# A change to a kernel

A Trainium2 kernel in raw Bass. Each change is traced through the code before it is run; then its result is given, and at the end why.

## The inputs

The reference program's inputs, by name, type and shape:

~~~text
x: float32 [16, 512, 512]
ctx_1024: float32 [16, 512, 512]
mask_Bx1xSxS2_fk1: float32 [16, 1, 512, 512]
L0_xattn_Wq: float32 [512, 1024]
L0_xattn_bq: float32 [1024]
L0_xattn_Wk: float32 [512, 1024]
L0_xattn_bk: float32 [1024]
L0_xattn_Wv: float32 [512, 1024]
L0_xattn_bv: float32 [1024]
L0_xattn_Wo: float32 [1024, 512]
L0_xattn_bo: float32 [512]
L0_xattn_gamma: float32 [512]
L0_xattn_beta: float32 [512]
~~~

## The kernel

This version passes the check below.

~~~python
from contextlib import ExitStack
import concourse.bass as bass
from concourse import mybir
F32 = mybir.dt.float32
F32R = mybir.dt.float32r
ALU = mybir.AluOpType
ACT = mybir.ActivationFunctionType
P = 128
B, S, D = 16, 512, 512
H, DH = 16, 64
GROUPS = 2
GH = H // GROUPS
GW = GH * DH
PAIRS = GH // 2
QT, KT, DT = S // P, S // P, D // P
SCORE_SCALE = 1.0 / 8.0
LN_EPS = 1e-05
RAW_SLOTS = 4
NX = QT + KT
NSTAGED = NX + KT
DMA = 16
SCORE_BANKS, PT_BANKS, FREE_STAGES = 2, 2, 2
CTX_BANKS = 1
FILL_SCHEDULE = [
    (0, 1, "K", 2), (0, 3, "B", 0), (0, 4, "B", 1), (0, 5, "B", 2), (0, 6, "B", 3),
    (1, 1, "Q", 2),
    (2, 0, "K", 3), (2, 2, "Q", 3),
    (3, 0, "X", 0), (3, 1, "X", 1), (3, 2, "X", 2), (3, 3, "X", 3),
    (3, 4, "X", 4), (3, 5, "X", 5), (3, 6, "X", 6), (3, 7, "X", 7),
    (4, 1, "K", 0), (4, 4, "A", 0), (4, 6, "A", 1),
    (5, 0, "Q", 0), (5, 2, "A", 2), (5, 4, "A", 3),
    (6, 0, "K", 1), (6, 2, "Q", 1),
    (7, 4, "V", 0), (7, 5, "V", 1), (7, 6, "V", 2), (7, 7, "V", 3),
]
FILL_BANKS = 3
FILL_BANK = {(kind, k): n % FILL_BANKS for n, (_, _, kind, k) in enumerate(FILL_SCHEDULE)}
def is_ahead(kind, k):
    return kind in "XV" or (kind in "KQ" and k < 2)
def fills(slot, step, first, last):
    for s, t, kind, k in FILL_SCHEDULE:
        if (s, t) != (slot, step):
            continue
        if (kind == "B" and first) or (is_ahead(kind, k) and last):
            continue
        yield kind, k
def cross_attention(nc, x, c, mask, wq, bq, wk, bk, wv, bv, wo, bo, gamma, beta, out):
    ctx = ExitStack()
    with ctx:
        def sb(name, shape, dt=F32):
            return ctx.enter_context(nc.sbuf_tensor(name, shape, dt))
        def ps(name, shape):
            return ctx.enter_context(nc.psum_tensor(name, shape, F32))
        def sem(name):
            return ctx.enter_context(nc.semaphore(name))
        partial = nc.dram_tensor("partial", (B, S, D), F32, kind="Internal").ap()
        w_hi = {w: sb(f"w{w}_hi", [P, DT, GW], F32R) for w in "qkv"}
        w_lo = {w: sb(f"w{w}_lo", [P, DT, GW], F32R) for w in "qkv"}
        w_hi["o"] = sb("wo_hi", [P, PAIRS, D], F32R)
        w_lo["o"] = sb("wo_lo", [P, PAIRS, D], F32R)
        xT = {t: (sb(f"{t}T_hi", [P, DT, S], F32R), sb(f"{t}T_lo", [P, DT, S], F32R)) for t in "cx"}
        q_stack = sb("q_stack", [P, 2, 2, S], F32R)
        k_twice = sb("k_twice", [P, 2, 2, 2, S], F32R)
        v_sb = sb("v_sb", [P, KT, 2 * GW], F32R)
        mask_sb = sb("mask_sb", [P, QT, S])
        acc = sb("acc", [P, QT, D])
        raw = sb("raw", [P, RAW_SLOTS, D])
        stage = sb("stage", [P, 2, S])
        probs = sb("probs", [P, 2, QT, S])
        pT_hi = sb("pT_hi", [P, KT, S], F32R)
        pT_lo = sb("pT_lo", [P, KT, S], F32R)
        ctxT_hi = sb("ctxT_hi", [P, 2, S], F32R)
        ctxT_lo = sb("ctxT_lo", [P, 2, S], F32R)
        ctxT = sb("ctxT", [P, S])
        gamma_b, beta_b, bo_b = sb("gamma_b", [P, D]), sb("beta_b", [P, D]), sb("bo_b", [P, D])
        ident = sb("ident", [P, P])
        bias_col = {n: sb(f"b{n}_col", [P, GROUPS * PAIRS]) for n in "qkv"}
        row_max, neg_max = sb("row_max", [P, 2, QT]), sb("neg_max", [P, 2, QT])
        row_sum, inv_sum = sb("row_sum", [P, 2, QT]), sb("inv_sum", [P, 2, QT])
        stats, moments = sb("stats", [P, QT, 6]), sb("moments", [P, QT, 2])
        eps4, half4 = sb("eps4", [P, QT]), sb("half4", [P, QT])
        var_eps, rstd = sb("var_eps", [P, QT]), sb("rstd", [P, QT])
        score_ps = ps("score_ps", [P, SCORE_BANKS, S])
        pT_ps = ps("pT_ps", [P, PT_BANKS, S])
        ctx_ps = ps("ctx_ps", [P, S])
        fill_ps = ps("fill_ps", [P, FILL_BANKS, S])
        consts_in = sem("consts_in")
        consts_set = sem("consts_set")
        w_in = {w: sem(f"w_in_{w}") for w in "qkvo"}
        w_hi_done = sem("w_hi_done")
        w_split = sem("w_split")
        raw_in = [sem(f"raw_in{r}") for r in range(RAW_SLOTS)]
        mask_in = [sem(f"mask_in{q}") for q in range(QT)]
        acc_in = [sem(f"acc_in{q}") for q in range(QT)]
        stored = [sem(f"stored{q}") for q in range(QT)]
        x_ready = sem("x_ready")
        v_ready = sem("v_ready")
        staged = sem("staged")
        stage_hi = sem("stage_hi")
        stage_split = sem("stage_split")
        qk_ready = sem("qk_ready")
        qk_hi = sem("qk_hi")
        qk_lo = sem("qk_lo")
        k_dup = [[sem(f"k_dup{i}{a}") for a in "ab"] for i in range(2)]
        s_ready = sem("s_ready")
        masked = sem("masked")
        max_negated = sem("max_negated")
        exp_done = sem("exp_done")
        sum_inverted = sem("sum_inverted")
        p_ready = sem("p_ready")
        t_ready = sem("t_ready")
        pT_hi_done = sem("pT_hi_done")
        pT_split = sem("pT_split")
        pv_ready = sem("pv_ready")
        ctx_crossed = sem("ctx_crossed")
        ctx_added = sem("ctx_added")
        ctx_hi_done = sem("ctx_hi_done")
        ctx_split = sem("ctx_split")
        out_ready = sem("out_ready")
        acc_added = sem("acc_added")
        bo_added = sem("bo_added")
        stats_done = sem("stats_done")
        moments_done = sem("moments_done")
        eps_added = sem("eps_added")
        rstd_done = sem("rstd_done")
        centered = sem("centered")
        normed = sem("normed")
        waits_passed = sem("waits_passed")
        def staged_no(n, kind, k):
            return n * NSTAGED + (k if kind == "X" else NX + k) + 1
        def qk_no(n, kind, p):
            return n * 2 * PAIRS + 2 * p + (kind == "Q") + 1
        def out_no(n, kind, q):
            return n * 2 * QT + (q if kind == "A" else QT + q) + 1
        def fill_read(n, kind, k):
            if kind in "XV":
                return staged, staged_no(n, kind, k)
            if kind in "KQ":
                return qk_lo, qk_no(n, kind, k)
            return acc_added, out_no(n, kind, k)
        def batch_of(it, kind, k):
            if kind == "B":
                return it - 1
            return it + 1 if is_ahead(kind, k) else it
        def batches(eng, prologue, body, epilogue):
            for g in range(GROUPS):
                prologue(g)
                body(g, 0, True, False)
                with eng.Fori(1, B - 1) as b:
                    body(g, b, False, False)
                body(g, B - 1, False, True)
                epilogue(g)
        def wait_alone(eng, semaphore, value):
            eng.wait_ge(semaphore, value)
            if not isinstance(value, int):
                eng.sem_inc(waits_passed, 1)
        def head_at(it, h, last):
            if h < GH:
                return it, h
            return (None, None) if last else (it + 1, h - GH)
        def v_part(tile, lo):
            view = v_sb[:, tile, :].rearrange("p (j a e) -> p j a e", a=4, e=DH)
            return view[:, :, 1:3, :] if lo else view[:, :, 0:4:3, :]
        block = ctx.enter_context(nc.Block())
        @block.sync
        def _(sp):
            for n, vec in (("q", bq), ("k", bk), ("v", bv)):
                with nc.allow_non_contiguous_dma(reason="once, 1024 values to columns"):
                    sp.dma_start(bias_col[n][:, :], vec.rearrange("(j p) -> p j", p=P)).then_inc(consts_in, DMA)
            for dst, vec in ((gamma_b, gamma), (beta_b, beta), (bo_b, bo)):
                sp.dma_start(dst[:, :], vec.partition_broadcast(P)).then_inc(consts_in, DMA)
            def load_raw(n, b, j):
                if isinstance(n, int) and n * NX + j < RAW_SLOTS:
                    pass
                else:
                    sp.wait_ge(x_ready, n * NX + j - RAW_SLOTS + 1)
                src, t = (c, j) if j < KT else (x, j - KT)
                sp.dma_start(raw[:, j % RAW_SLOTS, :], src[b, t * P:(t + 1) * P, :]).then_inc(
                    raw_in[j % RAW_SLOTS], DMA)
            def load_mask(n, b, q):
                if not (isinstance(n, int) and n == 0):
                    sp.wait_ge(masked, (n * GH - 1) * QT + q + 1 + SCORE_BANKS)
                sp.dma_start(mask_sb[:, q, :], mask[b, 0, q * P:(q + 1) * P, :]).then_inc(mask_in[q], DMA)
            def load_acc(g, it, b, q):
                if not (isinstance(it, int) and it == 0):
                    sp.wait_ge(stored[q], it * DMA)
                src = (x, partial)[g]
                sp.dma_start(acc[:, q, :], src[b, q * P:(q + 1) * P, :]).then_inc(acc_in[q], DMA)
            def store(g, it, b, q):
                if g == 0:
                    sp.wait_ge(acc_added, out_no(it, "B", q))
                else:
                    sp.wait_ge(normed, (it - B) * QT + q + 1)
                dst = (partial, out)[g]
                sp.dma_start(dst[b, q * P:(q + 1) * P, :], acc[:, q, :]).then_inc(stored[q], DMA)
            def prologue(g):
                if g:
                    sp.wait_ge(out_ready, out_no(g * B - 1, "B", QT - 1))
                cols = slice(g * GW, (g + 1) * GW)
                for i, (w, mat) in enumerate((("q", wq), ("k", wk), ("v", wv), ("o", wo))):
                    if i >= 2:
                        sp.wait_ge(w_split, 4 * g + i - 1)
                    src = mat[cols, :].rearrange("(j p) n -> p j n", p=P) if w == "o" else \
                        mat[:, cols].rearrange("(j p) n -> p j n", p=P)
                    sp.dma_start(probs[:, i % 2, :, :], src).then_inc(w_in[w], DMA)
                    if i < 2:
                        for j in range(4 * i, 4 * i + 4):
                            if i == 0:
                                load_raw(g * B, 0, j)
                for j in range(RAW_SLOTS, NX):
                    load_raw(g * B, 0, j)
                for q in range(QT):
                    load_mask(g * B, 0, q)
            def body(g, b, first, last):
                it = b + g * B
                if not last:
                    for j in range(RAW_SLOTS):
                        load_raw(it + 1, b + 1, j)
                for q in range(QT):
                    if not first:
                        store(g, it - 1, b - 1, q)
                if g == 0:
                    for q in range(QT):
                        load_acc(g, it, b, q)
                if not last:
                    for j in range(RAW_SLOTS, NX):
                        load_raw(it + 1, b + 1, j)
                if g == 1:
                    for q in range(QT):
                        load_acc(g, it, b, q)
                if not last:
                    for q in range(QT):
                        load_mask(it + 1, b + 1, q)
            def epilogue(g):
                for q in range(QT):
                    store(g, g * B + B - 1, B - 1, q)
            batches(sp, prologue, body, epilogue)
            for q in range(QT):
                sp.wait_ge(stored[q], GROUPS * B * DMA)
        @block.tensor
        def _(pe):
            def three_products(bank, lhs, rhs, tiles, more=None):
                todo = [(a, r, t) for t in tiles for a, r in ((0, 0), (1, 0), (0, 1))]
                for n, (a, r, t) in enumerate(todo):
                    mm = nc.tensor.matmul(bank, lhs(a, t), rhs(r, t), start=(n == 0), stop=(n == len(todo) - 1))
                return mm
            def fill(n, kind, k, free):
                if free is not None:
                    pe.wait_ge(*free)
                bank = fill_ps[:, FILL_BANK[kind, k], :]
                if kind == "X":
                    pe.wait_ge(raw_in[k % RAW_SLOTS], (n * (NX // RAW_SLOTS) + k // RAW_SLOTS + 1) * DMA)
                    for t in range(DT):
                        mm = nc.tensor.transpose(bank[:, t * P:(t + 1) * P], raw[:, k % RAW_SLOTS, t * P:(t + 1) * P],
                                                 ident[:, :])
                    mm.then_inc(x_ready, 1)
                elif kind in "KQ":
                    if k == 0:
                        pe.wait_ge(stage_split, staged_no(n, "X", NX - 1 if kind == "Q" else KT - 1) + FREE_STAGES)
                    w = kind.lower()
                    act = xT["x" if kind == "Q" else "c"]
                    three_products(bank, lambda a, t: (w_hi, w_lo)[a][w][:, t, k * P:(k + 1) * P],
                                   lambda r, t: act[r][:, t, :], range(DT)).then_inc(qk_ready, 1)
                elif kind == "V":
                    three_products(bank, lambda a, t: xT["c"][a][:, t, k * P:(k + 1) * P],
                                   lambda r, t: (w_hi, w_lo)[r]["v"][:, t, :], range(DT)).then_inc(v_ready, 1)
                else:
                    pair0 = 0 if kind == "A" else 2
                    if k == 0:
                        pe.wait_ge(ctx_split, n * PAIRS + pair0 + 2)
                    three_products(bank, lambda a, t: (ctxT_hi, ctxT_lo)[a][:, t % 2, k * P:(k + 1) * P],
                                   lambda r, t: (w_hi, w_lo)[r]["o"][:, t, :], (pair0, pair0 + 1)).then_inc(out_ready, 1)
            def scores(n, h, q):
                par, ab = (h // 2) % 2, h % 2
                if q == 0:
                    pe.wait_ge(qk_lo, qk_no(n, "Q", h // 2))
                    pe.wait_ge(k_dup[par][ab], (n * 2 + h // 4 + 1) * DMA)
                pe.wait_ge(masked, (n * GH + h) * QT + q + 1)
                bank = score_ps[:, q % SCORE_BANKS, :]
                qs = q_stack[:, par, ab, q * P:(q + 1) * P]
                nc.tensor.matmul(bank, qs, k_twice[:, par, ab, 0, :], start=True, stop=False)
                nc.tensor.matmul(bank, qs, k_twice[:, par, ab, 1, :], start=False, stop=True).then_inc(s_ready, 1)
            def transposes(it, h, t):
                if t == 0:
                    pe.wait_ge(p_ready, (it * GH + h + 1) * QT)
                pe.wait_ge(pT_split, (it * GH + h) * KT + t + 1)
                for q in range(QT):
                    mm = nc.tensor.transpose(pT_ps[:, t % PT_BANKS, q * P:(q + 1) * P],
                                             probs[:, h % 2, q, t * P:(t + 1) * P], ident[:, :])
                mm.then_inc(t_ready, 1)
            def values(it, h, t):
                if h == 0 and t == 0:
                    pe.wait_ge(stage_split, staged_no(it, "V", KT - 1) + FREE_STAGES)
                if t == 0:
                    pe.wait_ge(ctx_added, it * GH + h + 1)
                pe.wait_ge(pT_split, (it * GH + h) * KT + t + 1 + PT_BANKS)
                v = v_sb[:, t, h * P:(h + 1) * P]
                nc.tensor.matmul(ctx_ps[:, :], v, pT_hi[:, t, :], start=(t == 0), stop=False)
                mm = nc.tensor.matmul(ctx_ps[:, :], v, pT_lo[:, t, :], start=False, stop=(t == KT - 1))
                if t == KT - 1:
                    mm.then_inc(pv_ready, 1)
            users = {}
            def prologue(g):
                n = g * B
                if g == 0:
                    pe.wait_ge(consts_set, 4)
                users.clear()
                for kind, k in [("X", j) for j in range(NX)] + [("K", 0), ("Q", 0), ("K", 1), ("Q", 1)] + \
                        [("V", t) for t in range(KT)]:
                    bank = FILL_BANK[kind, k]
                    free = users.get(bank)
                    if free is None and g:
                        free = (acc_added, out_no(n - 1, "B", QT - 1))
                    if (kind, k) == ("K", 0):
                        pe.wait_ge(w_split, 4 * g + 4)
                    fill(n, kind, k, free)
                    users[bank] = fill_read(n, kind, k)
                for h in range(2):
                    for q in range(QT):
                        scores(n, h, q)
            def body(g, b, first, last):
                it = b + g * B
                users.clear()
                users.update((FILL_BANK["V", t], fill_read(it, "V", t)) for t in range(KT))
                for slot in range(GH):
                    for step in range(8):
                        if step < 4:
                            transposes(it, slot, step)
                        else:
                            values(it, slot, step - 4)
                            n, h = head_at(it, slot + 2, last)
                            if n is not None:
                                scores(n, h, step - 4)
                        for kind, k in fills(slot, step, first, last):
                            n = batch_of(it, kind, k)
                            bank = FILL_BANK[kind, k]
                            fill(n, kind, k, users[bank])
                            users[bank] = fill_read(n, kind, k)
            def epilogue(g):
                it = g * B + B - 1
                for q in range(QT):
                    bank = FILL_BANK["B", q]
                    fill(it, "B", q, users[bank])
                    users[bank] = fill_read(it, "B", q)
            batches(pe, prologue, body, epilogue)
        @block.scalar
        def _(act):
            def evacuate(n, kind, k):
                bank = fill_ps[:, FILL_BANK[kind, k], :]
                if kind in "XV":
                    i = staged_no(n, kind, k)
                    act.wait_ge(*((x_ready, n * NX + k + 1) if kind == "X" else (v_ready, n * KT + k + 1)))
                    act.wait_ge(stage_split, i)
                    slot = (k if kind == "X" else NX + k) % 2
                    nc.scalar.activation(stage[:, slot, :], bank, ACT.Copy).then_inc(staged, 1)
                elif kind in "KQ":
                    act.wait_ge(qk_ready, qk_no(n, kind, k))
                    for ab, part in ((0, slice(0, DH)), (1, slice(DH, P))):
                        dst = k_twice[part, k % 2, ab, 0, :] if kind == "K" else q_stack[part, k % 2, ab, :]
                        last = nc.scalar.activation(dst, bank[part, :], ACT.Identity,
                                                    bias=bias_of(kind, n, k)[part, :])
                    last.then_inc(qk_hi, 1)
            group = [0]
            def bias_of(kind, n, k):
                col = group[0] * PAIRS + k
                return bias_col[kind.lower()][:, col:col + 1]
            def duplicate_keys(n, p):
                act.wait_ge(qk_lo, qk_no(n, "K", p))
                for ab, (a, z) in ((0, (slice(0, DH), slice(DH, P))), (1, (slice(DH, P), slice(0, DH)))):
                    act.dma_start(k_twice[z, p % 2, ab, :, :].bitcast(F32),
                                  k_twice[a, p % 2, ab, :, :].bitcast(F32)).then_inc(k_dup[p % 2][ab], DMA)
            def exponentials(n, h, half):
                act.wait_ge(max_negated, (n * GH + h) * 2 + half + 1)
                for q in (2 * half, 2 * half + 1):
                    nc.scalar.activation(probs[:, h % 2, q, :], probs[:, h % 2, q, :], ACT.Exp,
                                         bias=neg_max[:, h % 2, q:q + 1],
                                         accum_out=row_sum[:, h % 2, q:q + 1]).then_inc(exp_done, 1)
            def transposed_hi(it, h, t):
                act.wait_ge(t_ready, (it * GH + h) * KT + t + 1)
                nc.scalar.activation(pT_hi[:, t, :], pT_ps[:, t % PT_BANKS, :], ACT.Copy).then_inc(pT_hi_done, 1)
            def cross(it, h):
                act.wait_ge(pv_ready, it * GH + h + 1)
                if h % 2 == 0 and not (isinstance(it, int) and it == 0 and h == 0):
                    act.wait_ge(ctx_split, it * PAIRS + h // 2)
                dst, src = (slice(0, DH), slice(DH, P)) if h % 2 == 0 else (slice(DH, P), slice(0, DH))
                nc.scalar.activation(ctxT[dst, :], ctx_ps[src, :], ACT.Copy).then_inc(ctx_crossed, 1)
            def prologue(g):
                group[0] = g
                if g == 0:
                    act.wait_ge(consts_in, 6 * DMA)
                n = g * B
                for i, w in enumerate("qkvo"):
                    act.wait_ge(w_in[w], (g + 1) * DMA)
                    nc.scalar.activation(w_hi[w][:, :, :], probs[:, i % 2, :, :], ACT.Copy).then_inc(w_hi_done, 1)
                for j in range(NX):
                    evacuate(n, "X", j)
                for p in range(2):
                    evacuate(n, "K", p)
                    duplicate_keys(n, p)
                    evacuate(n, "Q", p)
                for t in range(KT):
                    evacuate(n, "V", t)
                exponentials(n, 0, 0)
                exponentials(n, 0, 1)
                exponentials(n, 1, 0)
            def body(g, b, first, last):
                it = b + g * B
                for slot in range(GH):
                    for step in range(8):
                        if step < 4:
                            transposed_hi(it, slot, step)
                        if step == 0 and slot > 0:
                            cross(it, slot - 1)
                        for at, ahead, half in ((1, 1, 1), (7, 2, 0)):
                            n, h = head_at(it, slot + ahead, last)
                            if step == at and n is not None:
                                exponentials(n, h, half)
                        for kind, k in fills(slot, step, first, last):
                            evacuate(batch_of(it, kind, k), kind, k)
                            if kind == "K":
                                duplicate_keys(batch_of(it, kind, k), k)
                cross(it, GH - 1)
            batches(act, prologue, body, lambda g: None)
        @block.vector
        def _(dve):
            nc.vector.sem_inc(masked, SCORE_BANKS)
            nc.vector.sem_inc(pT_split, PT_BANKS)
            nc.vector.sem_inc(ctx_added, CTX_BANKS)
            group = [0]
            def mask_and_max(n, h, q):
                if h == 0:
                    dve.wait_ge(mask_in[q], (n + 1) * DMA)
                wait_alone(dve, s_ready, (n * GH + h) * QT + q + 1)
                nc.vector.tensor_tensor_reduce(
                    out=probs[:, h % 2, q, :], in0=score_ps[:, q % SCORE_BANKS, :], in1=mask_sb[:, q, :],
                    scale=SCORE_SCALE, scalar=-3.0e38, op0=ALU.mult, op1=ALU.max,
                    accum_out=row_max[:, h % 2, q:q + 1]).then_inc(masked, 1)
            def invert_sums(n, h, half):
                dve.wait_ge(exp_done, (n * GH + h) * QT + 2 * half + 2)
                cols = slice(2 * half, 2 * half + 2)
                nc.vector.reciprocal(inv_sum[:, h % 2, cols], row_sum[:, h % 2, cols]).then_inc(sum_inverted, 1)
            def transposed_lo(it, h, t):
                dve.wait_ge(pT_hi_done, (it * GH + h) * KT + t + 1)
                nc.vector.tensor_tensor(pT_lo[:, t, :], pT_ps[:, t % PT_BANKS, :], pT_hi[:, t, :],
                                        ALU.subtract).then_inc(pT_split, 1)
            def add_context(it, h):
                dve.wait_ge(ctx_crossed, it * GH + h + 1)
                part = slice(0, DH) if h % 2 == 0 else slice(DH, P)
                col = group[0] * PAIRS + h // 2
                nc.vector.scalar_tensor_tensor(
                    out=ctxT[part, :], in0=ctx_ps[part, :], scalar=bias_col["v"][part, col:col + 1],
                    in1=ctxT[part, :], op0=ALU.add, op1=ALU.add).then_inc(ctx_added, 1)
            def evacuate(n, kind, k):
                bank = fill_ps[:, FILL_BANK[kind, k], :]
                if kind in "KQ":
                    dve.wait_ge(qk_hi, qk_no(n, kind, k))
                    col = group[0] * PAIRS + k
                    for ab, part, other in ((0, slice(0, DH), slice(DH, P)), (1, slice(DH, P), slice(0, DH))):
                        hi = k_twice[part, k % 2, ab, 0, :] if kind == "K" else q_stack[part, k % 2, ab, :]
                        lo = k_twice[part, k % 2, ab, 1, :] if kind == "K" else q_stack[other, k % 2, ab, :]
                        last = nc.vector.scalar_tensor_tensor(
                            out=lo, in0=bank[part, :], scalar=bias_col[kind.lower()][part, col:col + 1], in1=hi,
                            op0=ALU.add, op1=ALU.subtract)
                    last.then_inc(qk_lo, 1)
                elif kind in "AB":
                    dve.wait_ge(out_ready, out_no(n, kind, k))
                    if kind == "A":
                        dve.wait_ge(acc_in[k], (n + 1) * DMA)
                        if group[0] == 0:
                            dve.wait_ge(bo_added, n * QT + k + 1)
                    else:
                        dve.wait_ge(acc_added, out_no(n, "A", k))
                    nc.vector.tensor_tensor(acc[:, k, :], bank, acc[:, k, :], ALU.add).then_inc(acc_added, 1)
            def layer_norm(it, slot, step):
                n = it - B
                if slot == 1 and step < 4:
                    dve.wait_ge(acc_added, out_no(it, "B", step))
                    nc.vector.bn_stats(stats[:, step, :], acc[:, step, :]).then_inc(stats_done, 1)
                elif slot == 1:
                    q = step - 4
                    wait_alone(dve, stats_done, n * QT + q + 1)
                    nc.vector.bn_aggr(moments[:, q, :], stats[:, q, :]).then_inc(moments_done, 1)
                elif slot == 2 and step < 4:
                    dve.wait_ge(moments_done, (n + 1) * QT)
                    nc.vector.scalar_tensor_tensor(
                        out=acc[:, step, :], in0=acc[:, step, :], scalar=moments[:, step, 0:1], in1=gamma_b[:, :],
                        op0=ALU.subtract, op1=ALU.mult).then_inc(centered, 1)
                elif slot == 2:
                    q = step - 4
                    dve.wait_ge(rstd_done, n + 1)
                    dve.wait_ge(centered, n * QT + q + 1)
                    nc.vector.scalar_tensor_tensor(
                        out=acc[:, q, :], in0=acc[:, q, :], scalar=rstd[:, q:q + 1], in1=beta_b[:, :],
                        op0=ALU.mult, op1=ALU.add).then_inc(normed, 1)
            def prologue(g):
                group[0] = g
                if g == 0:
                    dve.wait_ge(consts_in, 6 * DMA)
                n = g * B
                for i, w in enumerate("qkvo"):
                    dve.wait_ge(w_hi_done, 4 * g + i + 1)
                    nc.vector.tensor_tensor(w_lo[w][:, :, :], probs[:, i % 2, :, :], w_hi[w][:, :, :],
                                            ALU.subtract).then_inc(w_split, 1)
                for p in range(2):
                    evacuate(n, "K", p)
                    evacuate(n, "Q", p)
                for h in range(2):
                    for q in range(QT):
                        mask_and_max(n, h, q)
                    if h == 0:
                        invert_sums(n, 0, 0)
                        invert_sums(n, 0, 1)
            def body(g, b, first, last):
                it = b + g * B
                for slot in range(GH):
                    for step in range(8):
                        if step < 4:
                            transposed_lo(it, slot, step)
                        elif head_at(it, slot + 2, last)[0] is not None:
                            mask_and_max(*head_at(it, slot + 2, last), step - 4)
                        if step == 1 and slot > 0:
                            add_context(it, slot - 1)
                        n, h = head_at(it, slot + 1, last)
                        if n is not None and step in (1, 3):
                            invert_sums(n, h, (step - 1) // 2)
                        for kind, k in fills(slot, step, first, last):
                            evacuate(batch_of(it, kind, k), kind, k)
                        if g == 1 and not first and slot in (1, 2):
                            layer_norm(it - 1, slot, step)
                add_context(it, GH - 1)
            def epilogue(g):
                it = g * B + B - 1
                for q in range(QT):
                    evacuate(it, "B", q)
                if g == 1:
                    for slot in (1, 2):
                        for step in range(8):
                            layer_norm(it, slot, step)
            batches(dve, prologue, body, epilogue)
        @block.gpsimd
        def _(pool):
            nc.gpsimd.sem_inc(stage_split, FREE_STAGES)
            nc.gpsimd.memset(ident[:, :], 0.0).then_inc(consts_set, 1)
            nc.gpsimd.memset(eps4[:, :], LN_EPS).then_inc(consts_set, 1)
            nc.gpsimd.memset(half4[:, :], -0.5).then_inc(consts_set, 1)
            pool.wait_ge(consts_set, 3)
            nc.gpsimd.affine_select(out=ident[:, :], in_=ident[:, :], compare_op=ALU.not_equal, fill=1.0, base=0,
                                    pattern=[[-1, P]], channel_multiplier=1).then_inc(consts_set, 1)
            def split_staged(n, kind, k):
                i = staged_no(n, kind, k)
                wait_alone(pool, staged, i)
                if kind == "X":
                    hi, lo = (z[:, :, (k % KT) * P:(k % KT + 1) * P] for z in xT["c" if k < KT else "x"])
                    src = stage[:, k % 2, :].rearrange("p (t s) -> p t s", t=DT)
                else:
                    hi, lo = v_part(k, False), v_part(k, True)
                    src = stage[:, (NX + k) % 2, :].rearrange("p (j a e) -> p j a e", a=2, e=DH)
                nc.gpsimd.tensor_scalar(hi, src, 1.0, 1.0, ALU.mult, ALU.mult).then_inc(stage_hi, 1)
                pool.wait_ge(stage_hi, i)
                nc.gpsimd.tensor_tensor(lo, src, hi, ALU.subtract).then_inc(stage_split, 1)
            def negate_max(n, h, half):
                wait_alone(pool, masked, (n * GH + h) * QT + 2 * half + 2 + SCORE_BANKS)
                cols = slice(2 * half, 2 * half + 2)
                nc.gpsimd.tensor_scalar(neg_max[:, h % 2, cols], row_max[:, h % 2, cols], -1.0, 1.0, ALU.mult,
                                        ALU.mult).then_inc(max_negated, 1)
            def normalize(n, h, half):
                wait_alone(pool, sum_inverted, (n * GH + h) * 2 + half + 1)
                for q in (2 * half, 2 * half + 1):
                    nc.gpsimd.tensor_scalar(probs[:, h % 2, q, :], probs[:, h % 2, q, :], inv_sum[:, h % 2, q:q + 1],
                                            1.0, ALU.mult, ALU.mult).then_inc(p_ready, 1)
            def split_context(it, p):
                i = it * PAIRS + p + 1
                wait_alone(pool, ctx_added, it * GH + 2 * p + 2 + CTX_BANKS)
                nc.gpsimd.tensor_scalar(ctxT_hi[:, p % 2, :], ctxT[:, :], 1.0, 1.0, ALU.mult,
                                        ALU.mult).then_inc(ctx_hi_done, 1)
                pool.wait_ge(ctx_hi_done, i)
                nc.gpsimd.tensor_tensor(ctxT_lo[:, p % 2, :], ctxT[:, :], ctxT_hi[:, p % 2, :],
                                        ALU.subtract).then_inc(ctx_split, 1)
            def add_bo(it, q):
                pool.wait_ge(acc_in[q], (it + 1) * DMA)
                nc.gpsimd.tensor_tensor(acc[:, q, :], acc[:, q, :], bo_b[:, :], ALU.add).then_inc(bo_added, 1)
            def inverse_deviation(it):
                n = it - B
                pool.wait_ge(moments_done, (n + 1) * QT)
                nc.gpsimd.tensor_tensor(var_eps[:, :], moments[:, :, 1], eps4[:, :], ALU.add).then_inc(eps_added, 1)
                pool.wait_ge(eps_added, n + 1)
                nc.gpsimd.tensor_tensor(rstd[:, :], var_eps[:, :], half4[:, :], ALU.pow).then_inc(rstd_done, 1)
            def prologue(g):
                if g == 0:
                    pool.wait_ge(consts_in, 6 * DMA)
                n = g * B
                for j in range(NX):
                    split_staged(n, "X", j)
                for t in range(KT):
                    split_staged(n, "V", t)
                for half in range(2):
                    negate_max(n, 0, half)
                for half in range(2):
                    normalize(n, 0, half)
                negate_max(n, 1, 0)
            def body(g, b, first, last):
                it = b + g * B
                for slot in range(GH):
                    for step in range(8):
                        for at, ahead, work, half in ((0, 1, negate_max, 1), (2, 1, normalize, 0),
                                                      (4, 1, normalize, 1), (6, 2, negate_max, 0)):
                            n, h = head_at(it, slot + ahead, last)
                            if step == at and n is not None:
                                work(n, h, half)
                        if step == 2 and slot in (2, 4, 6):
                            split_context(it, slot // 2 - 1)
                        if g == 0 and slot == 3 and step < 4:
                            add_bo(it, step)
                        if g == 1 and not first and slot == 2 and step == 0:
                            inverse_deviation(it - 1)
                        for kind, k in fills(slot, step, first, last):
                            if kind in "XV":
                                split_staged(batch_of(it, kind, k), kind, k)
                split_context(it, PAIRS - 1)
            def epilogue(g):
                if g == 1:
                    inverse_deviation(g * B + B - 1)
            batches(pool, prologue, body, epilogue)
_INS = ['x', 'ctx_1024', 'mask_Bx1xSxS2_fk1', 'L0_xattn_Wq', 'L0_xattn_bq', 'L0_xattn_Wk', 'L0_xattn_bk',
        'L0_xattn_Wv', 'L0_xattn_bv', 'L0_xattn_Wo', 'L0_xattn_bo', 'L0_xattn_gamma', 'L0_xattn_beta']
def kernel(**inputs):
    import numpy as _np
    import concourse.bacc as _bacc
    from concourse import mybir as _mybir
    from concourse.bass_utils import run_bass_kernel_spmd as _run
    nc = _bacc.Bacc("TRN2", target_bir_lowering=False, num_devices=1, dynamic_dma_scratch_size=1024)
    arrays, args = {}, []
    for name in _INS:
        a = _np.ascontiguousarray(inputs[name])
        arrays[f"in_{name}"] = a
        args.append(nc.dram_tensor(f"in_{name}", a.shape, _mybir.dt.from_np(a.dtype), kind="ExternalInput").ap())
    args.append(nc.dram_tensor("out_0", (B, S, D), F32, kind="ExternalOutput").ap())
    cross_attention(nc, *args)
    r = _run(nc, [arrays], core_ids=[0])
    return r.results[0]["out_0"]
~~~

## The check

Each version is built for the chip and then run in the instruction-level simulator with its race detector on. The run must end, and the outputs must be finite and agree with the reference within bounds. A version can fail by a data race, a semaphore race, a deadlock, NaN or inf, wrong values, a read of memory that it has not written, or a refusal by the build. The simulator fills memory that was never written with NaN and refuses most reads of bytes that still belong to an earlier tile.

## Change 1, to the kernel above

~~~diff
--- before.py
+++ after.py
@@ -21,28 +21,34 @@
 DMA = 16
 SCORE_BANKS, PT_BANKS, FREE_STAGES = 2, 2, 2
 CTX_BANKS = 1
-FILL_SCHEDULE = [
-    (0, 1, "K", 2), (0, 3, "B", 0), (0, 4, "B", 1), (0, 5, "B", 2), (0, 6, "B", 3),
-    (1, 1, "Q", 2),
-    (2, 0, "K", 3), (2, 2, "Q", 3),
-    (3, 0, "X", 0), (3, 1, "X", 1), (3, 2, "X", 2), (3, 3, "X", 3),
-    (3, 4, "X", 4), (3, 5, "X", 5), (3, 6, "X", 6), (3, 7, "X", 7),
-    (4, 1, "K", 0), (4, 4, "A", 0), (4, 6, "A", 1),
-    (5, 0, "Q", 0), (5, 2, "A", 2), (5, 4, "A", 3),
-    (6, 0, "K", 1), (6, 2, "Q", 1),
-    (7, 4, "V", 0), (7, 5, "V", 1), (7, 6, "V", 2), (7, 7, "V", 3),
+SLOT_FILLS = [
+    [("K", 2), ("Q", 2)],
+    [("B", q) for q in range(QT)],
+    [("K", 3), ("Q", 3)],
+    [("X", j) for j in range(NX)],
+    [("K", 0), ("Q", 0)],
+    [("A", q) for q in range(QT)],
+    [("K", 1), ("Q", 1)],
+    [("V", t) for t in range(KT)],
 ]
 FILL_BANKS = 3
-FILL_BANK = {(kind, k): n % FILL_BANKS for n, (_, _, kind, k) in enumerate(FILL_SCHEDULE)}
+FILL_BANK = {fill: n % FILL_BANKS for n, fill in enumerate(f for slot in SLOT_FILLS for f in slot)}
+FILL_PARTS = {"K": DT, "Q": DT, "V": DT, "A": 2, "B": 2, "X": 1}
+PARTS_PER_STEP = {8: (1, 2, 2, 2, 1, 0, 0, 0), 16: (0, 1, 1, 1, 3, 3, 3, 4)}
+def part_table():
+    table = {}
+    for slot, todo in enumerate(SLOT_FILLS):
+        parts = [(kind, k, part) for kind, k in todo for part in range(FILL_PARTS[kind])]
+        for step, count in enumerate(PARTS_PER_STEP[len(parts)]):
+            table[slot, step], parts = parts[:count], parts[count:]
+    return table
+PARTS = part_table()
 def is_ahead(kind, k):
     return kind in "XV" or (kind in "KQ" and k < 2)
+def parts_of(slot, step, first, last):
+    return [p for p in PARTS[slot, step] if not (p[0] == "B" and first) and not (is_ahead(p[0], p[1]) and last)]
 def fills(slot, step, first, last):
-    for s, t, kind, k in FILL_SCHEDULE:
-        if (s, t) != (slot, step):
-            continue
-        if (kind == "B" and first) or (is_ahead(kind, k) and last):
-            continue
-        yield kind, k
+    return [(kind, k) for kind, k, part in parts_of(slot, step, first, last) if part == FILL_PARTS[kind] - 1]
 def cross_attention(nc, x, c, mask, wq, bq, wk, bk, wv, bv, wo, bo, gamma, beta, out):
     ctx = ExitStack()
     with ctx:
@@ -215,18 +221,17 @@
                 if not last:
                     for j in range(RAW_SLOTS):
                         load_raw(it + 1, b + 1, j)
-                for q in range(QT):
-                    if not first:
-                        store(g, it - 1, b - 1, q)
-                if g == 0:
-                    for q in range(QT):
-                        load_acc(g, it, b, q)
-                if not last:
+                if g == 1 and not last:
                     for j in range(RAW_SLOTS, NX):
                         load_raw(it + 1, b + 1, j)
-                if g == 1:
+                if not first:
                     for q in range(QT):
-                        load_acc(g, it, b, q)
+                        store(g, it - 1, b - 1, q)
+                for q in range(QT):
+                    load_acc(g, it, b, q)
+                if g == 0 and not last:
+                    for j in range(RAW_SLOTS, NX):
+                        load_raw(it + 1, b + 1, j)
                 if not last:
                     for q in range(QT):
                         load_mask(it + 1, b + 1, q)
@@ -238,13 +243,13 @@
                 sp.wait_ge(stored[q], GROUPS * B * DMA)
         @block.tensor
         def _(pe):
-            def three_products(bank, lhs, rhs, tiles, more=None):
-                todo = [(a, r, t) for t in tiles for a, r in ((0, 0), (1, 0), (0, 1))]
-                for n, (a, r, t) in enumerate(todo):
-                    mm = nc.tensor.matmul(bank, lhs(a, t), rhs(r, t), start=(n == 0), stop=(n == len(todo) - 1))
-                return mm
-            def fill(n, kind, k, free):
-                if free is not None:
+            def three_products(bank, lhs, rhs, tile, is_first, is_last):
+                nc.tensor.matmul(bank, lhs(0, tile), rhs(0, tile), start=is_first, stop=False)
+                nc.tensor.matmul(bank, lhs(1, tile), rhs(0, tile), start=False, stop=False)
+                return nc.tensor.matmul(bank, lhs(0, tile), rhs(1, tile), start=False, stop=is_last)
+            def fill(n, kind, k, part, free):
+                is_first, is_last = part == 0, part == FILL_PARTS[kind] - 1
+                if is_first and free is not None:
                     pe.wait_ge(*free)
                 bank = fill_ps[:, FILL_BANK[kind, k], :]
                 if kind == "X":
@@ -254,21 +259,27 @@
                                                  ident[:, :])
                     mm.then_inc(x_ready, 1)
                 elif kind in "KQ":
-                    if k == 0:
+                    if k == 0 and is_first:
                         pe.wait_ge(stage_split, staged_no(n, "X", NX - 1 if kind == "Q" else KT - 1) + FREE_STAGES)
                     w = kind.lower()
                     act = xT["x" if kind == "Q" else "c"]
-                    three_products(bank, lambda a, t: (w_hi, w_lo)[a][w][:, t, k * P:(k + 1) * P],
-                                   lambda r, t: act[r][:, t, :], range(DT)).then_inc(qk_ready, 1)
+                    mm = three_products(bank, lambda a, t: (w_hi, w_lo)[a][w][:, t, k * P:(k + 1) * P],
+                                        lambda r, t: act[r][:, t, :], part, is_first, is_last)
+                    if is_last:
+                        mm.then_inc(qk_ready, 1)
                 elif kind == "V":
-                    three_products(bank, lambda a, t: xT["c"][a][:, t, k * P:(k + 1) * P],
-                                   lambda r, t: (w_hi, w_lo)[r]["v"][:, t, :], range(DT)).then_inc(v_ready, 1)
+                    mm = three_products(bank, lambda a, t: xT["c"][a][:, t, k * P:(k + 1) * P],
+                                        lambda r, t: (w_hi, w_lo)[r]["v"][:, t, :], part, is_first, is_last)
+                    if is_last:
+                        mm.then_inc(v_ready, 1)
                 else:
-                    pair0 = 0 if kind == "A" else 2
+                    pair = part if kind == "A" else 2 + part
                     if k == 0:
-                        pe.wait_ge(ctx_split, n * PAIRS + pair0 + 2)
-                    three_products(bank, lambda a, t: (ctxT_hi, ctxT_lo)[a][:, t % 2, k * P:(k + 1) * P],
-                                   lambda r, t: (w_hi, w_lo)[r]["o"][:, t, :], (pair0, pair0 + 1)).then_inc(out_ready, 1)
+                        pe.wait_ge(ctx_split, n * PAIRS + pair + 1)
+                    mm = three_products(bank, lambda a, t: (ctxT_hi, ctxT_lo)[a][:, t % 2, k * P:(k + 1) * P],
+                                        lambda r, t: (w_hi, w_lo)[r]["o"][:, t, :], pair, is_first, is_last)
+                    if is_last:
+                        mm.then_inc(out_ready, 1)
             def scores(n, h, q):
                 par, ab = (h // 2) % 2, h % 2
                 if q == 0:
@@ -312,7 +323,8 @@
                         free = (acc_added, out_no(n - 1, "B", QT - 1))
                     if (kind, k) == ("K", 0):
                         pe.wait_ge(w_split, 4 * g + 4)
-                    fill(n, kind, k, free)
+                    for part in range(FILL_PARTS[kind]):
+                        fill(n, kind, k, part, free)
                     users[bank] = fill_read(n, kind, k)
                 for h in range(2):
                     for q in range(QT):
@@ -330,16 +342,18 @@
                             n, h = head_at(it, slot + 2, last)
                             if n is not None:
                                 scores(n, h, step - 4)
-                        for kind, k in fills(slot, step, first, last):
+                        for kind, k, part in parts_of(slot, step, first, last):
                             n = batch_of(it, kind, k)
                             bank = FILL_BANK[kind, k]
-                            fill(n, kind, k, users[bank])
-                            users[bank] = fill_read(n, kind, k)
+                            fill(n, kind, k, part, users[bank])
+                            if part == FILL_PARTS[kind] - 1:
+                                users[bank] = fill_read(n, kind, k)
             def epilogue(g):
                 it = g * B + B - 1
                 for q in range(QT):
                     bank = FILL_BANK["B", q]
-                    fill(it, "B", q, users[bank])
+                    for part in range(FILL_PARTS["B"]):
+                        fill(it, "B", q, part, users[bank])
                     users[bank] = fill_read(it, "B", q)
             batches(pe, prologue, body, epilogue)
         @block.scalar
@@ -472,19 +486,19 @@
                     nc.vector.tensor_tensor(acc[:, k, :], bank, acc[:, k, :], ALU.add).then_inc(acc_added, 1)
             def layer_norm(it, slot, step):
                 n = it - B
-                if slot == 1 and step < 4:
+                if slot == 2 and step < 4:
                     dve.wait_ge(acc_added, out_no(it, "B", step))
                     nc.vector.bn_stats(stats[:, step, :], acc[:, step, :]).then_inc(stats_done, 1)
-                elif slot == 1:
+                elif slot == 2:
                     q = step - 4
                     wait_alone(dve, stats_done, n * QT + q + 1)
                     nc.vector.bn_aggr(moments[:, q, :], stats[:, q, :]).then_inc(moments_done, 1)
-                elif slot == 2 and step < 4:
+                elif slot == 3 and step < 4:
                     dve.wait_ge(moments_done, (n + 1) * QT)
                     nc.vector.scalar_tensor_tensor(
                         out=acc[:, step, :], in0=acc[:, step, :], scalar=moments[:, step, 0:1], in1=gamma_b[:, :],
                         op0=ALU.subtract, op1=ALU.mult).then_inc(centered, 1)
-                elif slot == 2:
+                elif slot == 3:
                     q = step - 4
                     dve.wait_ge(rstd_done, n + 1)
                     dve.wait_ge(centered, n * QT + q + 1)
@@ -524,7 +538,7 @@
                             invert_sums(n, h, (step - 1) // 2)
                         for kind, k in fills(slot, step, first, last):
                             evacuate(batch_of(it, kind, k), kind, k)
-                        if g == 1 and not first and slot in (1, 2):
+                        if g == 1 and not first and slot in (2, 3):
                             layer_norm(it - 1, slot, step)
                 add_context(it, GH - 1)
             def epilogue(g):
@@ -532,7 +546,7 @@
                 for q in range(QT):
                     evacuate(it, "B", q)
                 if g == 1:
-                    for slot in (1, 2):
+                    for slot in (2, 3):
                         for step in range(8):
                             layer_norm(it, slot, step)
             batches(dve, prologue, body, epilogue)
@@ -610,7 +624,7 @@
                             split_context(it, slot // 2 - 1)
                         if g == 0 and slot == 3 and step < 4:
                             add_bo(it, step)
-                        if g == 1 and not first and slot == 2 and step == 0:
+                        if g == 1 and not first and slot == 3 and step == 0:
                             inverse_deviation(it - 1)
                         for kind, k in fills(slot, step, first, last):
                             if kind in "XV":
~~~

### Trace

1. The diff, in order.
 - `SLOT_FILLS` replaces the schedule, and `FILL_BANK` is renumbered.
 - `FILL_PARTS`, `PARTS_PER_STEP` and `PARTS` are new; `fills` now yields a fill at its last part.
 - The sync body is reordered: for g=1 raw tiles 4..7 precede store and `load_acc`; for g=0 they follow.
 - `three_products` and `fill` work per part, with the bank wait on the first part and the increment on the last. The `ctx_split` waits become per pair.
 - PE prologue, body and epilogue loop over parts.
 - `layer_norm` moves to slots 2 and 3, `inverse_deviation` to slot 3.

2. Table totals. K+Q gives 8 parts, four B or A give 8, eight X give 8, four V give 16. (1,2,2,2,1) sums to 8 and (0,1,1,1,3,3,3,4) to 16, so no part is dropped. Last parts: K at step 2, Q at step 4; B and A at steps 1, 2, 3, 4; X0 at 0, X1 and X2 at 1, X3 and X4 at 2, X5 and X6 at 3, X7 at 4; V0..V3 at 4, 5, 6, 7.

3. Banks: K2=0, Q2=1, B0..3=2,0,1,2, K3=0, Q3=1, X0..7=2,0,1,2,0,1,2,0, K0=1, Q0=2, A0..3=0,1,2,0, K1=1, Q1=2, V0..3=0,1,2,0. Can a group be cut by another in its bank? Parts run in list order, and neighbours sit in different banks. V0 is open over slot 7 steps 1 to 4; between its parts come only `pT_ps`, `ctx_ps` and `score_ps` work. The Trainium skill's PSUM page says a starting matmul clears bits of its own 2 KiB bank only, so partial sums in bank 0 survive. `start=is_first` occurs once per group.

4. Is a bank overwritten before it is read? Body start: `users` gives bank 0 to V3, 1 to V1, 2 to V2. K2 part 0 waits for `staged` of V3. A3 in bank 0 waits for `acc_added` of A0; V0 waits for A3; V3 waits for V0. First body without B: K3 waits for K2, X0 for V2. Last body without X and K0: A0 waits for K3, A1 for Q3, A2 for B3, then epilogue B0 for A2, B1 for A3, B2 for A1, B3 for B0. In the prologue K0 waits for X5, V0 for X7. `users[bank]` changes only at the last part, and the wait is taken at `is_first`. Closed.

5. Counter order. The q/k sequence is K2,Q2,K3,Q3 of n, then K0,Q0,K1,Q1 of n+1: 8n+5..8n+8, then 8n+9..8n+12, matching `qk_no`. The output sequence is B of it-1 (8(it-1)+5..+8), then A of it (8it+1..+4), matching `out_no`. X and V give 12n+1..12n+12. All are in order.

6. `q_stack` and `k_twice`: Q2 now lands at slot 0 step 4 instead of slot 1. Is half 0 still read? Its readers are heads 0 and 1, scored on PE in slots 6 and 7 of the previous body; the Q2 matmul follows them, and matmuls complete in program order. K3/Q3 in slot 2 overwrite the half of heads 2 and 3, scored in slots 0 and 1. Q0 at (4,4) follows heads 4 and 5 (slots 2, 3), Q1 at (6,4) follows heads 6 and 7 (slots 4, 5). Old duplicate DMAs were awaited by `k_dup` in those scores. Consumers: head 4 at slot 2, head 6 at 4, next head 0 at 6, next head 2 at slot 0, each behind `qk_lo` and `k_dup`.

7. `ctxT_hi` with B moved to slot 1. B of it-1 reads pairs 2 and 3 in halves 0 and 1. `split_context(it, 0)` rewrites half 0 after `ctx_added` >= 8it+3, initial 1 included, so after head 1. Head 1 needs `pv_ready` from `values(it,1,3)` at slot 1 step 7, while B3's last part is at slot 1 step 4. PE order closes it. A ends at (5,4); half 0 is next written after head 5, whose `pv_ready` is at (5,7).

8. The waits for `ctx_split` are 4n+1 then 4n+2 for A0's parts, 4n+3 then 4n+4 for B0's. Each names exactly the pair read. k>0 tiles come later: B1 part 0 follows B0 part 1 in step 1. The counter is raised by one engine only.

9. `xT`: X0 of the next batch is transposed at (3,0), after Q3's last part at (2,4), so `x_ready` covers old readers. K0 waits for the four c tiles, Q0 part 0 at (4,2) for X7. V and K1 follow these on PE.
 `v_sb`: V0 finishes at step 4 after `values(it,7,0)`; V1..V3 after t=1..3 likewise. Pool writes a tile only after `v_ready`.

10. Two X fills in a step: does the two-slot `stage` stall? ACT's X2 needs split X0 (pool step 0), X3 and X4 need splits X1 and X2 (pool step 1), X5 and X6 need X3 and X4 (pool step 2). Pool's `normalize` at step 2 needs DVE step 1, at step 4 DVE step 3, each needing an earlier or same-step ACT exp placed before the X evacuations. PE X4 needs `staged` of X1. No cycle.

11. Sync order, g=0: store waits for B in slot 1, `load_acc` follows, then raw 4..7 waits for X0..X3 in slot 3; `add_bo` in slot 3 finds `acc` loading. g=1: raw 4..7 are issued first, needing only PE slot 3; store waits for `normed` at slot 3 steps 4 to 7; `load_acc` then serves A at slot 5. Masks wait for head 7 in slot 5 and are used in slot 6. Had store stayed before raw 4..7 in g=1, X4 on PE in slot 3 would have waited on `normed` from DVE slot 3; the reorder avoids that coupling. Batch 16 loads `partial` after `stored` >= 256.

12. Layer norm: `bn_stats` in slot 2 waits for `acc_added` of B (slot 1). Pool's `inverse_deviation` at (3,0) waits for moments from DVE slot 2 steps 4 to 7, then DVE needs `rstd_done` at (3,4). Before it, pool waits only for `negate_max` of head 4, masked in DVE slot 2. The moments of the next batch come after DVE passed `rstd_done`, so pool's read is finished. The epilogue runs slots 2 and 3 with pool's epilogue supplying `rstd`. `acc` is stored after `normed`, reloaded after `stored`.

13. Two fills a step on ACT: `duplicate_keys` after K waits for `qk_lo`, which DVE produces in the same step after `transposed_lo`, needing only ACT's earlier `transposed_hi`. No new operand kinds or buffers appear, and PSUM remains 2+2+1+3 = 8 banks.

14. Weighing: no fault was found. The riskiest new access is B reading `ctxT_hi` in slot 1, closed by `pv_ready` on the last `values` of head 1 together with `split_context`'s `ctx_added` wait. The next is the sync reordering for g=1, which closes without a cycle. The forecast is that the version passes.

Verdict before the run: it passes the check (chance of passing: 92 in 100).

### Result

The version passed the check.

## Why change 1 passed

A near version deadlocked:

~~~text
DeadlockException: Deadlock detected!
simulate(): machine quiescent with 24 timeline(s) still parked — deadlock:
  core 0 I-10051: parked on SemWait { wait: SyncWait { sync_type: semaphore, id: 158, ant_name: Some("normed"), wait_mode: sem_ge_reg, wait_value: None, wait_reg: Some("SP_tmp_379") }, receive_overhead_ns: 0 }
  core 0 I-3950: parked on SemWait { wait: SyncWait { sync_type: semaphore, id: 108, ant_name: Some("raw_in0"), wait_mode: sem_ge_reg, wait_value: None, wait_reg: Some("PE_tmp_3947") }, receive_overhead_ns: 29 }
[cut]
~~~

From that version to this one:

~~~diff
--- before.py
+++ after.py
@@ -35,5 +35,5 @@
 FILL_BANK = {fill: n % FILL_BANKS for n, fill in enumerate(f for slot in SLOT_FILLS for f in slot)}
 FILL_PARTS = {"K": DT, "Q": DT, "V": DT, "A": 2, "B": 2, "X": 1}
-PARTS_PER_STEP = {8: (1, 2, 2, 2, 1, 0, 0, 0), 16: (0, 0, 0, 0, 4, 4, 4, 4)}
+PARTS_PER_STEP = {8: (1, 2, 2, 2, 1, 0, 0, 0), 16: (0, 1, 1, 1, 3, 3, 3, 4)}
 def part_table():
     table = {}
@@ -222,16 +222,15 @@
                     for j in range(RAW_SLOTS):
                         load_raw(it + 1, b + 1, j)
-                for q in range(QT):
-                    if not first:
-                        store(g, it - 1, b - 1, q)
-                if g == 0:
-                    for q in range(QT):
-                        load_acc(g, it, b, q)
-                if not last:
+                if g == 1 and not last:
                     for j in range(RAW_SLOTS, NX):
                         load_raw(it + 1, b + 1, j)
-                if g == 1:
+                if not first:
                     for q in range(QT):
-                        load_acc(g, it, b, q)
+                        store(g, it - 1, b - 1, q)
+                for q in range(QT):
+                    load_acc(g, it, b, q)
+                if g == 0 and not last:
+                    for j in range(RAW_SLOTS, NX):
+                        load_raw(it + 1, b + 1, j)
                 if not last:
                     for q in range(QT):
~~~

The risky place is the sync queue in group 1. In one body it issues raw tiles 4 to 7 of the next batch, and it stores the previous batch behind `sp.wait_ge(normed, ...)`. The change moves `layer_norm` to slots 2 and 3, so `normed` rises only in DVE slot 3, steps 4 to 7. PE reads X4 from raw slot 0 at slot 3 step 2.

The near version kept the four stores ahead of raw 4 to 7. The message shows SP parked on `normed` and PE on `raw_in0`. Raw 0 to 3 precede the stores, so the missing load is that of X4. PE then never reaches slot 3 step 4, whose `scores` must feed `mask_and_max` before DVE reaches the `normed` step. The cycle is SP, DVE, PE, SP.

`if g == 1 and not last:` with `load_raw` ahead of `store` breaks it: raw 4 to 7 then need `x_ready` of X0 to X3, the last of which is issued at slot 3 step 2 just before X4. In the earlier passing kernel the store also came first, but `normed` was produced in DVE slot 2 and X4 stood at slot 3 step 4. The rule, a queue blocked at a wait issues nothing behind it, follows from the code and the message. The register values awaited are not printed.

On a chip. No chip run of this version is shown, and a pass in the simulator leaves that open.

The trace in hindsight. The forecast was right. Step 11 decided it: it names the `normed` coupling that the near version's run shows. Two claims are too narrow. Step 12: "pool waits only for `negate_max` of head 4" omits `normalize` and `split_context(it, 0)`, which stand in pool slot 2 ahead of it; their DVE producers stand earlier than the slot 3 `rstd_done` wait, so no cycle forms. Step 13: "needing only ACT's earlier `transposed_hi`" omits `qk_hi`, which DVE's `evacuate` awaits; ACT raises it before `duplicate_keys` waits. The banks, counter ranges, `ctx_split` values and 256 recount correctly. The pass settles, for the simulator, the doubts on split groups in steps 3 and 4 and on `ctxT_hi` in step 7. No step rested on left-out lines.

To carry over. When work that feeds a store is moved later in a software-pipelined body, check every load queued behind that store's wait on the same DMA-issuing queue: its consumer must not stand ahead of the work that satisfies the store.
